# A change to a kernel

A Trainium2 kernel in raw Bass. Each change is traced through the code before it is run; then its result is given, and at the end why.

## The inputs

From the reference program:

~~~python
kernel_name = 'mk_xattn_ffn_d1_seqx_r8_f5f931'
~~~

The reference program's inputs, by name, type and shape:

~~~text
x: float32 [4, 512, 128]
ctx_1024: float32 [4, 77, 128]
L0_xattn_w_q: float32 [128, 128]
L0_xattn_b_q: float32 [128]
L0_xattn_w_kv: float32 [128, 256]
L0_xattn_b_kv: float32 [256]
L0_xattn_w_out: float32 [128, 128]
L0_xattn_b_out: float32 [128]
L0_ffn_gate_w: float32 [8, 128]
L0_ffn_gate_b: float32 [8]
L0_ffn_w1: float32 [8, 128, 176]
L0_ffn_b1: float32 [8, 176]
L0_ffn_w3: float32 [8, 128, 176]
L0_ffn_b3: float32 [8, 176]
L0_ffn_w2: float32 [8, 176, 128]
L0_ffn_b2: float32 [8, 128]
L0_ffn_sw1: float32 [128, 176]
L0_ffn_sb1: float32 [176]
L0_ffn_sw3: float32 [128, 176]
L0_ffn_sb3: float32 [176]
L0_ffn_sw2: float32 [176, 128]
L0_ffn_sb2: float32 [128]
~~~

## The kernel

This version passes the check below. Parts that the changes do not touch are left out, as marked.

~~~python
from contextlib import ExitStack
import concourse.bass as bass
from concourse import mybir
from concourse.alu_op_type import AluOpType as ALU
B, S, D, Z = 4, 512, 128, 77
HEADS, HD = 16, 8
E, HID = 8, 176
P = 128
NT = S // P
HZ = HEADS * Z
NZC = -(-HZ // P)
HZP = NZC * P
HALF = HZ // 2
QUART = HZ // 4
VC = HD + 1
VW_W = HEADS * VC
WIN_HEADS = 11
NFC = -(-(E + 1) * HID // P)
NEC = E * HID // P
FP = NFC * P
BANK = 512
EPS = 1e-5
MASK = 1e12
GW = 96
# ... lines 25 to 27 left out
C_ID, C_HM, C_TRI, C_ZM, C_LT = 0, P, P + HEADS, P + HEADS + Z, P + HEADS + Z + NZC * HEADS
C_END = C_LT + E * E
V_BQ, V_BK, V_BV, V_B1, V_B3 = 0, 1, 2, 3, 3 + NFC
V_BO = V_B3 + NFC
V_GB = V_BO + D
V_END = V_GB + E
def build(nc, x, ctx_t, ctx_rep, w_q, w_kv, w_out, gate_wt, w1, w3, w2, b2, vecs, consts, sel_rows, out):
# ... lines 35 to 38 left out
    with st:
        def sb(name, cols, dt=f32):
            return st.enter_context(nc.sbuf_tensor(name, [P, cols], dt))
        def bank(name, n=1):
            return st.enter_context(nc.psum_tensor(name, [P, n * BANK], f32))
        def sem(name):
            return st.enter_context(nc.semaphore(name))
        x_all = sb("x_all", B * S)
        xb_all = sb("xb_all", B * S)
        ctx_sb = sb("ctx_sb", B * Z)
        rep_cur = sb("rep_cur", REP)
        wq_sb = sb("wq_sb", D)
        wkv_sb = sb("wkv_sb", 2 * D)
        wo_sb = sb("wo_sb", D)
        gw_sb = sb("gw_sb", GW)
        cst = sb("cst", C_END)
        vec = sb("vec", V_END)
# ... lines 56 to 62 stand in the diff
        b2_st = sb("b2_st", D, f32r)
        sel = sb("sel", NEC * P, f32r)
# ... lines 65 to 70 stand in the diff
        nmr2 = sb("nmr2", NT)
# ... lines 72 to 78 stand in the diff
        pt = [sb(f"pt{i}", HZP) for i in range(2)]
        rden = sb("rden", 2 * HEADS)
        ao = sb("ao", S)
        aot = sb("aot", S)
        x1 = sb("x1", S)
        x2t = sb("x2t", S)
        x2t_hi, x2t_lo = sb("x2t_hi", S, f32r), sb("x2t_lo", S, f32r)
        gmax, gsum, grec = sb("gmax", NT), sb("gsum", NT), sb("grec", NT)
# ... lines 87 to 92 stand in the diff
        p_sb = [sb(f"p_sb{i}", S) for i in range(2)]
        t_sb = [sb(f"t_sb{i}", S) for i in range(2)]
        rb_sb = sb("rb_sb", S)
        pr_sb = [sb(f"pr_sb{i}", S) for i in range(2)]
        h_sb = [sb(f"h_sb{i}", S) for i in range(4)]
        h_hi = [sb(f"h_hi{i}", S, f32r) for i in range(3)]
        h_lo = [sb(f"h_lo{i}", S, f32r) for i in range(3)]
        y_sb = sb("y_sb", S)
        ps_lg = bank("ps_lg", 2)
        ps_t = bank("ps_t")
        ps_m = bank("ps_m")
        ps_u, ps_v = bank("ps_u"), bank("ps_v")
        ps_rby = bank("ps_rby", 2)
        ps_rb = ps_rby[:, 0:BANK]
        ps_y = ps_rby[:, BANK:2 * BANK]
        ident = cst[:, C_ID:C_ID + P]
        bq, bk, bv = (vec[:, v:v + 1] for v in (V_BQ, V_BK, V_BV))
        vw4 = vw[:, :].rearrange("p (c h v) -> p c h v", c=NZC, h=HEADS)
        rw3 = rw[:, :].rearrange("p (t n) -> p t n", t=NT)
        def tile_of(ap, t):
            return ap[:, t * P:(t + 1) * P]
        def turn_bank(f, g):
            return ps_t if f is not None else (ps_t, ps_u, ps_v)[g]
        def lg_banks(f, half):
            return ps_rby if f is None and half % 2 else ps_lg
        def group(g):
            return range(4 * g, min(4 * g + 4, NZC))
        def routed(n):
            return CHUNKS[n] < NEC
        NSH = NFC - NEC
        def h_slot(n):
# ... lines 124 to 129 stand in the diff
        kv_in = sem("kv_in")
        attn_in, wo_in = sem("attn_in"), sem("wo_in")
# ... lines 132 to 138 stand in the diff
        ln2_stats, ln2_mv, ln2_eps, ln2_rstd = (sem(n) for n in ("ln2_stats", "ln2_mv", "ln2_eps", "ln2_rstd"))
# ... lines 140 to 147 stand in the diff
        pt_ps_ready, pt_moved = sem("pt_ps_ready"), sem("pt_moved")
        av_ready, rden_ready, ao_ready = sem("av_ready"), sem("rden_ready"), sem("ao_ready")
# ... lines 150 to 164 stand in the diff
            with engine.Fori(1, B) as a:
                body(a, a - 1)
            body(None, B - 1)
        block = st.enter_context(nc.Block())
        @block.sync
        def _(sp):
            sp.dma_start(x_all[:, 0:S], x[0, :, :]).then_inc(x0_in, 16)
# ... lines 172 to 174 left out
            sp.dma_start(cst[:, :], consts).then_inc(attn_in, 16)
            sp.dma_start(wq_sb[:, :], w_q).then_inc(attn_in, 16)
            sp.dma_start(rep_cur[:, :], ctx_rep[:, 0:REP]).then_inc(attn_in, 16)
            sp.dma_start(x_all[:, S:B * S].rearrange("p (b n) -> p b n", b=B - 1),
                         x[1:B, :, :].rearrange("b p n -> p b n")).then_inc(x_in, 16)
            sp.dma_start(wo_sb[:, :], w_out).then_inc(wo_in, 16)
            sp.dma_start(w1_sb[:, 0:(E + 1) * HID], w1).then_inc(ffn_in, 16)
            sp.dma_start(w3_sb[:, 0:(E + 1) * HID], w3).then_inc(ffn_in, 16)
            sp.dma_start(w2_sb[:, 0:FP - D], w2[:, 0:FP - D]).then_inc(ffn_in, 16)
            last = (E + 1) * HID - (NFC - 1) * P
            sp.wait_ge(pads, 5)
            sp.dma_start(w2_sb[0:last, FP - D:FP], w2[0:last, FP - D:FP]).then_inc(ffn_in, 16)
            sp.dma_start(gw_sb[:, 0:E], gate_wt).then_inc(ffn_in, 16)
            for q in range(3):
                sp.dma_start(b2_sb[32 * q:32 * q + E + 1, :], b2).then_inc(ffn_in, 16)
            for q in range(2):
                sp.dma_start(sel_sb[32 * q:32 * q + E, :], sel_rows).then_inc(ffn_in, 16)
            def fetch(b):
                sp.wait_ge(vp_ready, 3 * b)
                sp.dma_start(rep_cur[:, :], ctx_rep[:, bass.ds(b * REP, REP)]).then_inc(rep_in, 16)
                sp.wait_ge(ln1_done, B * NT)
                sp.wait_ge(xt_ps_ready, b)
                sp.dma_start(xn1[:, :], x_all[:, bass.ds(b * S, S)]).then_inc(xn1_in, 16)
            def store(b):
                sp.wait_ge(y_moved, b + 2)
# ... lines 200 to 208 left out
        def _(pool):
            pool.memset(mhalf[:, :], -0.5).then_inc(pads, 1)
            for pad in (w2_sb[:, FP - D:FP], b2_sb[:, :], sel_sb[:, :], gw_sb[:, :], w1_sb[:, (E + 1) * HID:FP],
# ... lines 212 to 218 stand in the diff
            def keys(a):
                pool.wait_ge(mx_ready, 2 * NT * a + 1)
                for kb, k in ((kb_hi, k_hi), (kb_lo, k_lo)):
                    pool.tensor_tensor(kb[:, :].rearrange("p (h z) -> p h z", h=HEADS),
# ... lines 223 to 228 stand in the diff
                pool.wait_ge(xb_ready, 1)
                pool.tensor_tensor(b2_st[third, :], b2_sb[third, :], b2_st[third, :].bitcast(f32), ALU.subtract).then_inc(w_split, 1)
                pool.wait_ge(w_split, 1)
                for i, (lo, w, hi) in enumerate(((w1_lo, w1_sb, w1_hi), (w3_lo, w3_sb, w3_hi), (w2_lo, w2_sb, w2_hi))):
                    pool.wait_ge(w_his, 2 + i)
                    pool.tensor_tensor(lo[:, :], w[:, :], hi[:, :].bitcast(f32), ALU.subtract).then_inc(w_split, 1)
            def multiply(f, n):
# ... lines 236 to 242 stand in the diff
                pool.wait_ge(down_done, k + 1)
                pool.tensor_tensor(h_lo[n % 3][:, :], h_sb[h_slot(n)][:, :], h_hi[n % 3][:, :].bitcast(f32),
                                   ALU.subtract).then_inc(h_lo_ready, 1)
            def body(a, f):
                if f is None:
                    pool.wait_ge(ln1_eps, 1)
                    rstd_step(rstd1[:, 0:NT], veps1[:, 0:NT]).then_inc(ln1_rstd, 1)
                    pool.wait_ge(attn_in, 16 * N_ATTN_IN)
# ... lines 251 to 256 stand in the diff
                    pool.tensor_tensor(xb_all[:, :].rearrange("p (t d) -> p t d", d=D),
                                       x_all[:, :].rearrange("p (t d) -> p t d", d=D),
                                       vec[:, V_BO:V_BO + D].unsqueeze(1).broadcast_to([P, B * NT, D]),
# ... lines 260 to 263 left out
                for n in range(NFC):
                    if n == T0 + NT + 2 and a is not None:
                        pool.wait_ge(ln2_eps, a + 1)
                        rstd_step(rstd2[:, :], veps2[:, :]).then_inc(ln2_rstd, 1)
                    if f is not None and n in SPLIT:
                        lower(f, n)
                    if f is not None and n in AIDED:
                        multiply(f, n)
            pipeline(pool, body)
        @block.scalar
        def _(act):
            for s, credit in ((pt_moved, 1), (u_moved, 1), (y_moved, 1), (out_done, 16)):
                act.sem_inc(s, credit)
            act.wait_ge(k_proj, 1)
            act.activation(k_f[:, :], ps_t[:, 0:B * Z], ACT.Identity, bias=bk).then_inc(k_bias, 1)
            def halve():
                act.wait_ge(ffn_in, 16 * N_FFN_IN)
                act.wait_ge(pads, N_PADS)
                act.activation(w2_sb[:, NEC * P:FP], w2_sb[:, NEC * P:FP], ACT.Copy, scale=0.5).then_inc(w2_half, 1)
            def normalise_2(a, tiles):
                act.wait_ge(ln2_shift, a + 1)
# ... lines 285 to 296 stand in the diff
                act.wait_ge(lg_sub, a * 2 * NT + half + 2)
                act.activation(part, part, ACT.Exp).then_inc(exp_done, 1)
            def move_pt(a, t, g, f):
                cols = min(BANK, HZP - g * BANK)
# ... lines 301 to 303 left out
                act.activation(pt[t % 2][:, g * BANK:g * BANK + cols], turn_bank(f, g)[:, 0:cols], ACT.Copy).then_inc(pt_moved, 1)
            def move_aot(a):
                act.wait_ge(aot_ps_ready, a + 1)
                act.activation(aot[:, :], ps_t[:, :], ACT.Identity, bias=bv).then_inc(aot_ready, 1)
            def move_x2(a):
                act.wait_ge(x2_ps_ready, a + 1)
                act.activation(x2t[:, :], ps_t[:, :], ACT.Copy).then_inc(x2_ready, 1)
            def x2_upper(f):
                act.wait_ge(x2_ps_ready, f + 1)
                act.wait_ge(v_ready, f * NFC + 1)
                act.activation(x2t_hi[:, :], ps_t[:, :], ACT.Copy).then_inc(x2_hi_ready, 1)
# ... lines 315 to 323 stand in the diff
                act.wait_ge(p_ready, k + 1)
                act.activation(u_sb[n % 2][:, :], ps_u[:, :], ACT.Identity, bias=vec[:, V_B1 + c:V_B1 + c + 1]) \
                    .then_inc(u_moved, 1)
            def move_rb(f, n):
                if n not in AIDED:
# ... lines 329 to 335 stand in the diff
                act.activation(t_sb[n % 2][:, :], p_sb[n % 2][:, :], ACT.Tanh, scale=0.5).then_inc(t_ready, 1)
            def upper(f, n):
                if n not in SPLIT:
                    return
                k = f * NFC + n
                act.wait_ge(h_ready, k + 1)
                act.wait_ge(down_done, k + 1)
                act.activation(h_hi[n % 3][:, :], h_sb[h_slot(n)][:, :], ACT.Copy).then_inc(h_hi_ready, 1)
            def move_y(f):
                act.wait_ge(down_done, f * NFC + NFC + 3)
                act.wait_ge(out_done, 16 * f + 16)
                act.activation(y_sb[:, :], ps_y[:, :], ACT.Copy).then_inc(y_moved, 1)
# ... lines 348 to 369 stand in the diff
                    if at and t == NT + 3:
                        normalise_2(a, range(0, 2))
                    if at and 0 <= t < NT:
                        move_pt(a, t, 2, f)
                    if at and n == NFC - 1:
# ... lines 375 to 380 left out
                    if at and -1 <= t < NT - 1:
                        exps(a, 2 * t + 3)
# ... lines 383 to 388 left out
                if ff:
                    move_y(f)
# ... lines 391 to 397 stand in the diff
                    dve.wait_ge(ffn_in, 16 * N_FFN_IN)
                    dve.tensor_copy(b2_st[:, :], b2_sb[:, :]).then_inc(w_his, 1)
                if i == 2:
                    dve.wait_ge(w2_half, 1)
                hi, w = ((w1_hi, w1_sb), (w3_hi, w3_sb), (w2_hi, w2_sb), (sel, sel_sb))[i]
                dve.tensor_copy(hi[:, :], w[:, :]).then_inc(w_his, 1)
            def stats1_step(tiles):
                for t in tiles:
                    dve.bn_stats(stats1[:, 6 * t:6 * t + 6], tile_of(x_all, t)).then_inc(ln1_stats, 1)
# ... lines 407 to 414 left out
            def normalise1(part, tiles):
                dve.wait_ge(ln1_rstd, part + 1)
                if part == 1:
                    dve.wait_ge(xb_ready, 1)
# ... lines 419 to 439 stand in the diff
                dst = lg[t % 2][:, g * HALF:(g + 1) * HALF].rearrange("p (a h z) -> p a h z", a=2, z=Z)
                m = mx[:, g * 8:g * 8 + 8].rearrange("p (a h) -> p a h", a=2)
                src = lg_banks(f, half)[:, :].rearrange("p (a n) -> p a n", a=2)[:, :, 0:QUART].rearrange("p a (h z) -> p a h z", z=Z)
                dve.wait_ge(lg_ready, k + 1)
# ... lines 444 to 455 stand in the diff
            def normalise(a, pr):
                src = ps_m[:, 0:2 * VW_W].rearrange("p (t h v) -> p t h v", t=2, v=VC)
                rd = rden[:, :].rearrange("p (t h) -> p t h", t=2)
                dve.wait_ge(av_ready, a * NT + 2 * pr + 2)
                dve.reciprocal(rd, src[:, :, :, HD]).then_inc(rden_ready, 1)
                dve.wait_ge(rden_ready, 2 * a + pr + 1)
                dve.tensor_tensor(ao[:, 2 * pr * P:2 * (pr + 1) * P].rearrange("p (t h v) -> p t h v", t=2, v=HD),
                                  src[:, :, :, 0:HD], rd.unsqueeze(3).broadcast_to([P, 2, HEADS, HD]),
                                  ALU.mult).then_inc(ao_ready, 1)
            def residual(a):
                dve.wait_ge(proj_ready, a + 1)
                dve.wait_ge(xb_ready, 1)
                dve.tensor_tensor(x1[:, :], ps_m[:, :], xb_all[:, bass.ds(a * S, S)], ALU.add).then_inc(x1_ready, 1)
            def stats2_step(a):
                dve.wait_ge(x1_ready, a + 1)
                for t in range(NT):
                    dve.bn_stats(stats2[:, 6 * t:6 * t + 6], tile_of(x1, t)).then_inc(ln2_stats, 1)
# ... lines 473 to 480 left out
            def shift2(a):
                dve.wait_ge(ln2_rstd, a + 1)
                dve.scalar_tensor_tensor(nmr2[:, :], mv2[:, :].rearrange("p (t s) -> p t s", s=2)[:, :, 0], -1.0,
                                         rstd2[:, :], ALU.mult, ALU.mult).then_inc(ln2_shift, 1)
# ... lines 485 to 491 stand in the diff
            def per_token(ap):
                return ap[:, :].unsqueeze(2).broadcast_to([P, NT, E])
            def tok(ap):
                return ap[:, :].rearrange("p (t e) -> p t e", t=NT)
            def router_scores(f):
                scores = ps_m[:, 0:NT * GW].rearrange("p (t n) -> p t n", t=NT)[:, :, 0:E]
                dve.wait_ge(gate_ready, f + 1)
                link(f, 1, dve.tensor_reduce(gmax[:, :], scores, AX, ALU.max))
                dve.tensor_tensor(tok(ge), scores, per_token(gmax), ALU.subtract).then_inc(gsub_ready, 1)
            def router_softmax(f):
                dve.wait_ge(gexp_ready, f + 1)
                link(f, 2, dve.tensor_reduce(gsum[:, :], tok(ge), AX, ALU.add))
                link(f, 3, dve.reciprocal(grec[:, :], gsum[:, :]))
                link(f, 4, dve.tensor_tensor(tok(gs), tok(ge), per_token(grec), ALU.mult))
                link(f, 5, dve.tensor_tensor(tok(gbias), tok(gs),
                                             vec[:, V_GB:V_GB + E].unsqueeze(1).broadcast_to([P, NT, E]), ALU.add))
            def router_compare(f):
                mine = tok(gbias).unsqueeze(3).broadcast_to([P, NT, E, E])
                others = tok(gbias).unsqueeze(2).broadcast_to([P, NT, E, E])
                dve.tensor_tensor(cgt[:, :].rearrange("p (t e f) -> p t e f", e=E, f=E), others, mine, ALU.is_gt)
                last = dve.tensor_tensor(ceq[:, :].rearrange("p (t e f) -> p t e f", e=E, f=E), others, mine, ALU.is_equal)
                last.then_inc(gchain, 1)
            def router_choose(f):
                dve.wait_ge(gchain, f * LINKS + 6)
                eqt = ceq[:, :].rearrange("p (t n) -> p t n", t=NT)
                link(f, 7, dve.tensor_tensor(eqt, eqt, cst[:, C_LT:C_LT + E * E].unsqueeze(1).broadcast_to([P, NT, E * E]), ALU.mult))
                link(f, 8, dve.tensor_tensor(cgt[:, :], cgt[:, :], ceq[:, :], ALU.add))
# ... lines 519 to 531 stand in the diff
                dve.wait_ge(u_moved, k + 2)
                if n >= 2:
                    dve.wait_ge(t_ready, k - 1)
                    if not routed(n - 2):
                        dve.wait_ge(h_ready, k - 1)
# ... lines 537 to 543 stand in the diff
                    dve.wait_ge(rb_ready, e + 1)
# ... lines 545 to 552 stand in the diff
                dve.scalar_tensor_tensor(h_sb[h_slot(n)][:, :], t_sb[n % 2][:, :], 1.0, src[:, :],
                                         ALU.add, ALU.mult).then_inc(h_ready, 1)
            def body(a, f):
                at, ff = a is not None, f is not None
                if not ff:
# ... lines 558 to 561 left out
                    dve.wait_ge(k_bias, 1)
                    dve.tensor_copy(k_hi[:, :], k_f[:, :]).then_inc(k_split, 1)
# ... lines 564 to 580 stand in the diff
                        normalise(a, 0)
                    if at and t == NT:
# ... lines 583 to 587 left out
                    if ff and n >= 4:
                        multiply(f, n - 1)
# ... lines 590 to 597 left out
                        q_lower(a)
                    if at and not ff and n == 1:
# ... lines 600 to 621 stand in the diff
                    if at and 0 <= t < NT - 1:
                        logits(a, 2 * t + 3, f)
# ... lines 624 to 631 left out
                        stats1_step(range(t * NT, t * NT + NT))
                    if not ff and t == B - 1:
# ... lines 634 to 643 stand in the diff
                    p_step(a, 0)
            pipeline(dve, body)
        @block.tensor
        def _(pe):
            pe.sem_inc(v_ready, 1)
            def three(dst, hi, lo, mhi, mlo, start=True, stop=True):
                pe.matmul(dst, hi, mhi, start=start, stop=False)
                pe.matmul(dst, hi, mlo, start=False, stop=False)
                return pe.matmul(dst, lo, mhi, start=False, stop=stop)
            def transposes(src):
                for t in range(NT):
                    last = pe.transpose(tile_of(ps_t, t), tile_of(src, t), ident)
                return last
            pe.wait_ge(kv_in, 16 * N_KV_IN)
            pe.matmul(ps_t[:, 0:B * Z], wkv_sb[:, 0:D], ctx_sb[:, :], start=True, stop=True).then_inc(k_proj, 1)
            pe.wait_ge(k_bias, 1)
            def turn_x(a):
                if type(a) is int:
                    pe.wait_ge(attn_in, 16 * N_ATTN_IN)
                    pe.wait_ge(ln1_done, NT)
                else:
# ... lines 665 to 690 stand in the diff
                    last = pe.matmul(tile_of(dst, c - 4 * g), rep_cur[:, o:o + P], wkv_sb[:, D:2 * D], start=True, stop=True)
                last.then_inc(vp_ready, 1)
            def logits(a, half, f):
# ... lines 694 to 699 left out
                if f is not None:
                    pe.wait_ge(lg_sub, k + 1)
                elif half >= 2:
                    pe.wait_ge(lg_sub, k)
                for i in range(2):
                    cols = slice(g * HALF + i * QUART, g * HALF + (i + 1) * QUART)
                    last = three(lg_banks(f, half)[:, i * BANK:i * BANK + QUART], tile_of(q_hi, t), tile_of(q_lo, t), kb_hi[:, cols], kb_lo[:, cols])
                last.then_inc(lg_ready, 1)
            def turn_probs(a, t, g, f):
                k = a * 3 * NT + 3 * t + g
# ... lines 710 to 716 stand in the diff
                    pe.wait_ge(pt_moved, k - 1)
                for c in group(g):
                    last = pe.transpose(tile_of(turn_bank(f, g), c - 4 * g), tile_of(lg[t % 2], c), ident)
                last.then_inc(pt_ps_ready, 1)
            def weigh(a, t):
                pe.wait_ge(pt_moved, a * 3 * NT + 3 * t + 4)
                if t == 0:
                    pe.wait_ge(vw_ready, 3 * a + 4)
                    pe.wait_ge(ones_ready, 1)
# ... lines 726 to 728 left out
                for c in range(NZC):
                    w0 = 0 if c == 0 else min(c * P // Z, HEADS - WIN_HEADS) * VC
                    w1_ = VW_W if c == 0 else w0 + WIN_HEADS * VC
                    last = pe.matmul(ps_m[:, o + w0:o + w1_], tile_of(pt[t % 2], c),
                                     vw[:, c * VW_W + w0:c * VW_W + w1_], start=(c == 0), stop=(c == NZC - 1))
                last.then_inc(av_ready, 1)
# ... lines 735 to 737 left out
            def project(a):
                pe.wait_ge(aot_ready, a + 1)
                pe.wait_ge(wo_in, 16)
                for t in range(NT):
                    last = pe.matmul(tile_of(ps_m, t), tile_of(aot, t), wo_sb[:, :], start=True, stop=True)
                last.then_inc(proj_ready, 1)
# ... lines 744 to 746 left out
            def router(a):
                pe.wait_ge(x2_ready, a + 1)
                pe.wait_ge(ffn_in, 16 * N_FFN_IN)
                for t in range(NT):
                    last = pe.matmul(ps_m[:, t * GW:(t + 1) * GW], tile_of(x2t, t), gw_sb[:, :], start=True, stop=True)
                last.then_inc(gate_ready, 1)
            def up_u(f, n):
                k, c = f * NFC + n, CHUNKS[n]
                pe.wait_ge(u_moved, k + 1)
                three(ps_u[:, :], tile_of(w1_hi, c), tile_of(w1_lo, c), x2t_hi[:, :], x2t_lo[:, :]).then_inc(u_ready, 1)
            def up_v(f, n):
                k, c = f * NFC + n, CHUNKS[n]
                pe.wait_ge(p_ready, k + 2)
                three(ps_v[:, :], tile_of(w3_hi, c), tile_of(w3_lo, c), x2t_hi[:, :], x2t_lo[:, :]).then_inc(v_ready, 1)
            def spread(f, n):
# ... lines 762 to 788 stand in the diff
                if at:
                    turn_x(a)
                for n in range(1, NFC):
# ... lines 792 to 794 left out
                    if ff and n == 1:
                        up_v(f, n)
# ... lines 797 to 800 left out
                    if at and n == 1:
                        values(a, 0, f)
                    if at and n == 2:
                        values(a, 1, f)
                    if ff and n == 2:
                        up_v(f, n)
                    if ff and n == 3:
                        turn_rw(a, f)
                    if ff and at and n == 3:
# ... lines 810 to 820 stand in the diff
                        values(a, 2, f)
                        logits(a, 1, f)
                    if at and 0 <= t < NT:
                        turn_probs(a, t, 0, f)
# ... lines 825 to 841 stand in the diff
                        logits(a, 2 * t + 3, f)
                    if at and 0 <= t < NT:
# ... lines 844 to 846 left out
                if ff:
                    spread(f, NFC - 1)
                    down(f, NFC - 3)
                if at:
# ... lines 851 to 855 left out
                    up_v(a, 0)
                if ff:
                    down(f, NFC - 2)
                    down(f, NFC - 1, stop=True)
# ... lines 860 to 885 left out
        np.eye(P, dtype=f),
# ... lines 887 to 905 left out
~~~

## The check

Each version is built for the chip and then run in the instruction-level simulator with its race detector on. The run must end, and the outputs must be finite and agree with the reference within bounds. A version can fail by a data race, a semaphore race, a deadlock, NaN or inf, wrong values, a read of memory that it has not written, or a refusal by the build. The simulator fills memory that was never written with NaN and refuses most reads of bytes that still belong to an earlier tile.

## Change 1, to the kernel above

~~~diff
--- before.py
+++ after.py
@@ -56,7 +56,6 @@
         w1_sb, w3_sb, w2_sb = sb("w1_sb", FP), sb("w3_sb", FP), sb("w2_sb", FP)
         b2_sb = sb("b2_sb", D)
         sel_sb = sb("sel_sb", NEC * P)
-        wq_hi, wq_lo = sb("wq_hi", D, f32r), sb("wq_lo", D, f32r)
         w1_hi, w1_lo = sb("w1_hi", FP, f32r), sb("w1_lo", FP, f32r)
         w3_hi, w3_lo = sb("w3_hi", FP, f32r), sb("w3_lo", FP, f32r)
         w2_hi, w2_lo = sb("w2_hi", FP, f32r), sb("w2_lo", FP, f32r)
@@ -65,6 +64,7 @@
         k_f = sb("k_f", B * Z)
         k_hi, k_lo = sb("k_hi", B * Z, f32r), sb("k_lo", B * Z, f32r)
         kb_hi, kb_lo = sb("kb_hi", HZ, f32r), sb("kb_lo", HZ, f32r)
+        v_sb = sb("v_sb", HZP)
         vw = sb("vw", NZC * VW_W)
         stats1, mv1, veps1, rstd1 = sb("stats1", B * NT * 6), sb("mv1", B * NT * 2), sb("veps1", B * NT), sb("rstd1", B * NT)
         stats2, mv2, veps2, rstd2 = sb("stats2", NT * 6), sb("mv2", NT * 2), sb("veps2", NT), sb("rstd2", NT)
@@ -72,7 +72,7 @@
         mhalf = sb("mhalf", B * NT)
         spare = sb("spare", 1)
         xn1, xn2 = sb("xn1", S), sb("xn2", S)
-        xt_hi, xt_lo = sb("xt_hi", S, f32r), sb("xt_lo", S, f32r)
+        xt = sb("xt", S)
         q_hi, q_lo = sb("q_hi", S, f32r), sb("q_lo", S, f32r)
         lg = [sb(f"lg{i}", HZP) for i in range(2)]
         mx = sb("mx", 2 * HEADS)
@@ -87,6 +87,7 @@
         ge, gs, gbias = sb("ge", NT * E), sb("gs", NT * E), sb("gbias", NT * E)
         cgt, ceq = sb("cgt", NT * E * E), sb("ceq", NT * E * E)
         rank, chosen = sb("rank", NT * E), sb("chosen", NT * E)
+        rw_hi = sb("rw_hi", NT * E, f32r)
         rw = sb("rw", NT * P)
         rwt = sb("rwt", S, f32r)
         u_sb = [sb(f"u_sb{i}", S) for i in range(2)]
@@ -124,6 +125,7 @@
             return n % 3 if n else 3
         SPLIT = list(range(3, 8))
         AIDED = [2, 8, 9, 10, 11]
+        ALONE = [n for n in range(NFC) if routed(n) and n not in AIDED]
         def before(chunks, n):
             return sum(1 for i in chunks if i < n)
         x0_in, x_in = sem("x0_in"), sem("x_in")
@@ -132,7 +134,7 @@
         ffn_in = sem("ffn_in")
         out_done = sem("out_done")
         pads = sem("pads")
-        wq_split, k_proj, k_bias, k_split = sem("wq_split"), sem("k_proj"), sem("k_bias"), sem("k_split")
+        k_proj, k_bias, k_split = sem("k_proj"), sem("k_bias"), sem("k_split")
         ones_ready, xb_ready = sem("ones_ready"), sem("xb_ready")
         w2_half, w_his, w_split = sem("w2_half"), sem("w_his"), sem("w_split")
         ln1_stats, ln1_mv, ln1_eps, ln1_rstd = (sem(n) for n in ("ln1_stats", "ln1_mv", "ln1_eps", "ln1_rstd"))
@@ -140,8 +142,8 @@
         ln1_done, ln2_shift = sem("ln1_done"), sem("ln2_shift")
         xn2_ready = sem("xn2_ready")
         kb_ready, rep_in, xn1_in = sem("kb_ready"), sem("rep_in"), sem("xn1_in")
-        vp_ready, vw_ready = sem("vp_ready"), sem("vw_ready")
-        xt_ps_ready, xt_hi_ready, xt_lo_ready = sem("xt_ps_ready"), sem("xt_hi_ready"), sem("xt_lo_ready")
+        vp_ready, v_moved, vw_ready = sem("vp_ready"), sem("v_moved"), sem("vw_ready")
+        xt_ps_ready, xt_ready = sem("xt_ps_ready"), sem("xt_ready")
         q_ps_ready, q_hi_ready, q_lo_ready = sem("q_ps_ready"), sem("q_hi_ready"), sem("q_lo_ready")
         lg_ready, lg_masked, exp_done = sem("lg_ready"), sem("lg_masked"), sem("exp_done")
         mx_ready, lg_sub = sem("mx_ready"), sem("lg_sub")
@@ -150,15 +152,15 @@
         aot_ps_ready, aot_ready, proj_ready, x1_ready = (sem(n) for n in ("aot_ps_ready", "aot_ready", "proj_ready", "x1_ready"))
         x2_ps_ready, x2_ready, x2_hi_ready, x2_lo_ready = (sem(n) for n in ("x2_ps_ready", "x2_ready", "x2_hi_ready", "x2_lo_ready"))
         gate_ready, gchain, gexp_ready, gsub_ready = sem("gate_ready"), sem("gchain"), sem("gexp_ready"), sem("gsub_ready")
-        rw_ready, rwt_ps_ready, rwt_hi_ready, rwt_ready = (sem(n) for n in ("rw_ready", "rwt_ps_ready", "rwt_hi_ready", "rwt_ready"))
+        rw_ready, rwt_ps_ready, rwt_ready = (sem(n) for n in ("rw_ready", "rwt_ps_ready", "rwt_ready"))
         u_ready, u_moved = sem("u_ready"), sem("u_moved")
         v_ready, p_ready = sem("v_ready"), sem("p_ready")
         t_ready, rb_ready, pr_ready, h_ready = sem("t_ready"), sem("rb_ready"), sem("pr_ready"), sem("h_ready")
         h_hi_ready = sem("h_hi_ready")
-        h_lo_ready, rb_moved = sem("h_lo_ready"), sem("rb_moved")
+        h_lo_ready, rb_moved, pr_aided = sem("h_lo_ready"), sem("rb_moved"), sem("pr_aided")
         down_done = sem("down_done")
         y_moved = sem("y_moved")
-        N_KV_IN, N_ATTN_IN, N_FFN_IN, N_PADS = 3, 3, 10, 13
+        N_KV_IN, N_ATTN_IN, N_FFN_IN, N_PADS = 3, 3, 10, 12
         T0 = 4
         def pipeline(engine, body):
             body(0, None)
@@ -212,7 +214,7 @@
                         w3_sb[:, (E + 1) * HID:FP], lg[0][:, HZ:HZP], lg[1][:, HZ:HZP], rw[:, :]):
                 pool.memset(pad, 0.0).then_inc(pads, 1)
             pool.wait_ge(pads, 10)
-            for q in range(3):
+            for q in (0, 2):
                 pool.memset(rw3[:, :, 32 * q + E:32 * q + E + 1], 1.0).then_inc(pads, 1)
             def rstd_step(out_, in_):
                 return pool.tensor_tensor(out_, in_, mhalf[:, 0:in_.shape[1]], ALU.pow)
@@ -223,6 +225,16 @@
                                        k[:, bass.ds(a * Z, Z)].bitcast(f32).unsqueeze(1).broadcast_to([P, HEADS, Z]),
                                        cst[:, C_HM:C_HM + HEADS].unsqueeze(2).broadcast_to([P, HEADS, Z]),
                                        ALU.mult).then_inc(kb_ready, 1)
+            def values(a, g):
+                c0, n = group(g)[0], len(group(g))
+                pool.wait_ge(v_moved, 3 * a + g + 1)
+                if type(a) is int:
+                    pool.wait_ge(ones_ready, 1)
+                pool.tensor_tensor(vw4[:, c0:c0 + n, :, 0:HD],
+                                   v_sb[:, c0 * P:(c0 + n) * P].rearrange("p (c h v) -> p c h v", c=n, v=HD),
+                                   cst[:, C_ZM + c0 * HEADS:C_ZM + (c0 + n) * HEADS]
+                                   .rearrange("p (c h) -> p c h", c=n).unsqueeze(3).broadcast_to([P, n, HEADS, HD]),
+                                   ALU.mult).then_inc(vw_ready, 1)
             def weights():
                 third = slice(64, 96)
                 pool.wait_ge(w_his, 1)
@@ -236,7 +248,7 @@
                 pool.wait_ge(p_ready, f * NFC + n + 3)
                 pool.wait_ge(rb_moved, f * len(AIDED) + before(AIDED, n) + 2)
                 pool.wait_ge(h_ready, f * NFC + n - 1)
-                pool.tensor_tensor(pr_sb[n % 2][:, :], rb_sb[:, :], p_sb[n % 2][:, :], ALU.mult).then_inc(pr_ready, 1)
+                pool.tensor_tensor(pr_sb[n % 2][:, :], rb_sb[:, :], p_sb[n % 2][:, :], ALU.mult).then_inc(pr_aided, 1)
             def lower(f, n):
                 k = f * NFC + n
                 pool.wait_ge(h_hi_ready, f * len(SPLIT) + before(SPLIT, n) + 1)
@@ -251,6 +263,8 @@
                     pool.wait_ge(k_split, 2)
                 if a is not None:
                     keys(a)
+                    for g in range(3):
+                        values(a, g)
                 if f is None:
                     pool.wait_ge(x_in, 16)
                     pool.wait_ge(x0_in, 16)
@@ -285,12 +299,17 @@
                 for t in tiles:
                     act.activation(tile_of(xn2, t), tile_of(x1, t), ACT.Identity,
                                    bias=nmr2[:, t:t + 1], scale=rstd2[:, t:t + 1]).then_inc(xn2_ready, 1)
-            def xt_upper(a):
+            def move_xt(a):
                 act.wait_ge(xt_ps_ready, a + 1)
-                act.activation(xt_hi[:, :], ps_t[:, :], ACT.Copy).then_inc(xt_hi_ready, 1)
+                act.activation(xt[:, :], ps_t[:, :], ACT.Copy).then_inc(xt_ready, 1)
             def q_upper(a):
                 act.wait_ge(q_ps_ready, a + 1)
                 act.activation(q_hi[:, :], ps_m[:, :], ACT.Identity, bias=bq).then_inc(q_hi_ready, 1)
+            def move_values(a, g):
+                n = len(group(g)) * P
+                act.wait_ge(vp_ready, 3 * a + g + 1)
+                act.wait_ge(vw_ready, 3 * a + 1)
+                act.activation(v_sb[:, g * BANK:g * BANK + n], (ps_m if g == 1 else ps_t)[:, 0:n], ACT.Copy).then_inc(v_moved, 1)
             def exps(a, half):
                 t, g = divmod(half, 2)
                 part = lg[t % 2][:, g * HALF:(g + 1) * HALF]
@@ -315,9 +334,9 @@
             def router_exp(f):
                 act.wait_ge(gsub_ready, f + 1)
                 act.activation(ge[:, :], ge[:, :], ACT.Exp).then_inc(gexp_ready, 1)
-            def rwt_upper(f):
+            def move_rwt(f):
                 act.wait_ge(rwt_ps_ready, f + 1)
-                act.activation(rwt[:, :], ps_t[:, :], ACT.Copy).then_inc(rwt_hi_ready, 1)
+                act.activation(rwt[:, :], ps_t[:, :], ACT.Copy).then_inc(rwt_ready, 1)
             def u_step(f, n):
                 k, c = f * NFC + n, CHUNKS[n]
                 act.wait_ge(u_ready, k + 1)
@@ -329,7 +348,7 @@
                     return
                 e = f * NEC + n - NSH
                 act.wait_ge(rb_ready, e + 1)
-                act.wait_ge(pr_ready, e + 1)
+                act.wait_ge(pr_aided, f * len(AIDED) + before(AIDED, n) + 1)
                 act.activation(rb_sb[:, :], ps_rb[:, :], ACT.Copy).then_inc(rb_moved, 1)
             def tanh_step(f, n):
                 act.wait_ge(p_ready, f * NFC + n + 3)
@@ -348,22 +367,29 @@
             def body(a, f):
                 at, ff = a is not None, f is not None
                 if at:
-                    xt_upper(a)
+                    move_xt(a)
                 for n in range(1, NFC):
                     t = n - T0
                     if ff:
                         u_step(f, n)
                     if at and n == 1:
                         q_upper(a)
+                        if not ff:
+                            exps(a, 0)
+                        move_values(a, 0)
+                    if at and n == 2:
+                        move_values(a, 1)
                     if at and 0 <= t < NT:
                         move_pt(a, t, 0, f)
                         move_pt(a, t, 1, f)
                     if ff and n == 3:
-                        rwt_upper(f)
+                        move_rwt(f)
+                    if at and n == 3:
+                        move_values(a, 2)
                     if ff:
                         upper(f, n - 1)
                         move_rb(f, n - 1)
-                    if at and -1 <= t < NT - 1:
+                    if at and -1 <= t < NT - 1 and (ff or t >= 0):
                         exps(a, 2 * t + 2)
                     if at and t == NT:
                         move_aot(a)
@@ -391,7 +417,7 @@
             pipeline(act, body)
         @block.vector
         def _(dve):
-            for s, credit in ((lg_sub, 1), (mx_ready, 1), (vw_ready, 1), (p_ready, 2), (pr_ready, 1), (down_done, 3), (rb_moved, 1)):
+            for s, credit in ((lg_sub, 1), (mx_ready, 1), (vw_ready, 1), (p_ready, 2), (pr_ready, 1), (down_done, 3), (rb_moved, 1), (pr_aided, 1)):
                 dve.sem_inc(s, credit)
             def weights(i):
                 if i == 0:
@@ -419,21 +445,10 @@
                 for t in tiles:
                     dve.tensor_scalar(tile_of(xn1 if part == 0 else x_all, t), tile_of(x_all, t), mv1[:, 2 * t:2 * t + 1],
                                       rstd1[:, t:t + 1], ALU.subtract, ALU.mult).then_inc(ln1_done, 1)
-            def xt_lower(a):
-                dve.wait_ge(xt_hi_ready, a + 1)
-                dve.tensor_tensor(xt_lo[:, :], ps_t[:, :], xt_hi[:, :].bitcast(f32), ALU.subtract).then_inc(xt_lo_ready, 1)
             def q_lower(a):
                 dve.wait_ge(q_hi_ready, a + 1)
                 dve.scalar_tensor_tensor(q_lo[:, :], ps_m[:, :], bq, q_hi[:, :].bitcast(f32),
                                          ALU.add, ALU.subtract).then_inc(q_lo_ready, 1)
-            def values(a, g):
-                c0, n = group(g)[0], len(group(g))
-                dve.wait_ge(vp_ready, 3 * a + g + 1)
-                dve.tensor_tensor(vw4[:, c0:c0 + n, :, 0:HD],
-                                  (ps_m if g == 1 else ps_t)[:, 0:n * P].rearrange("p (c h v) -> p c h v", c=n, v=HD),
-                                  cst[:, C_ZM + c0 * HEADS:C_ZM + (c0 + n) * HEADS]
-                                  .rearrange("p (c h) -> p c h", c=n).unsqueeze(3).broadcast_to([P, n, HEADS, HD]),
-                                  ALU.mult).then_inc(vw_ready, 1)
             def logits(a, half, f):
                 t, g = divmod(half, 2)
                 k = a * 2 * NT + half
@@ -444,12 +459,10 @@
                 if half >= 4:
                     dve.wait_ge(pt_ps_ready, a * 3 * NT + 3 * (t - 1))
                 if t == 0:
-                    for i in range(2):
-                        dve.tensor_tensor(dst[:, i], src[:, i],
-                                          cst[:, C_TRI:C_TRI + Z].unsqueeze(1).broadcast_to([P, 4, Z]),
-                                          ALU.subtract).then_inc(lg_masked, 1)
+                    dve.tensor_tensor(dst, src, cst[:, C_TRI:C_TRI + Z].unsqueeze(1).unsqueeze(1).broadcast_to([P, 2, 4, Z]),
+                                      ALU.subtract).then_inc(lg_masked, 1)
                     src = dst
-                    dve.wait_ge(lg_masked, 4 * a + 2 * g + 2)
+                    dve.wait_ge(lg_masked, 2 * a + g + 1)
                 dve.tensor_reduce(m, src, AX, ALU.max).then_inc(mx_ready, 1)
                 dve.wait_ge(mx_ready, k + 2)
                 dve.tensor_tensor(dst, src, m.unsqueeze(3).broadcast_to([P, 2, 4, Z]), ALU.subtract).then_inc(lg_sub, 1)
@@ -485,7 +498,7 @@
             def x2_lower(f):
                 dve.wait_ge(x2_hi_ready, f + 1)
                 dve.tensor_tensor(x2t_lo[:, :], ps_t[:, :], x2t_hi[:, :].bitcast(f32), ALU.subtract).then_inc(x2_lo_ready, 1)
-            LINKS = 11
+            LINKS = 12
             def link(f, i, ins):
                 ins.then_inc(gchain, 1)
                 dve.wait_ge(gchain, f * LINKS + i)
@@ -519,13 +532,11 @@
                 link(f, 9, dve.tensor_reduce(rank[:, :], cgt[:, :].rearrange("p (n f) -> p n f", f=E), AX, ALU.add))
                 link(f, 10, dve.tensor_scalar(chosen[:, :], rank[:, :], 2.0, None, ALU.is_lt))
                 link(f, 11, dve.tensor_tensor(tok(gs), tok(gs), tok(chosen), ALU.mult))
-                for q in range(3):
-                    last = dve.tensor_copy(rw3[:, :, 32 * q:32 * q + E], tok(gs))
-                last.then_inc(rw_ready, 1)
-            def rwt_lower(f):
-                dve.wait_ge(rwt_hi_ready, f + 1)
-                dve.tensor_tensor(rwt[32:64, :], ps_t[32:64, :], rwt[32:64, :].bitcast(f32),
-                                  ALU.subtract).then_inc(rwt_ready, 1)
+                link(f, 12, dve.tensor_copy(rw_hi[:, :], gs[:, :]))
+                hi = tok(rw_hi).bitcast(f32)
+                dve.tensor_copy(rw3[:, :, 0:E], hi)
+                dve.tensor_copy(rw3[:, :, 64:64 + E], hi)
+                dve.tensor_tensor(rw3[:, :, 32:32 + E], tok(gs), hi, ALU.subtract).then_inc(rw_ready, 1)
             def p_step(f, n):
                 k, c = f * NFC + n, CHUNKS[n]
                 dve.wait_ge(v_ready, k + 2)
@@ -537,7 +548,7 @@
                 dve.scalar_tensor_tensor(p_sb[n % 2][:, :], ps_v[:, :], vec[:, V_B3 + c:V_B3 + c + 1],
                                          u_sb[n % 2][:, :], ALU.add, ALU.mult).then_inc(p_ready, 1)
             def multiply(f, n):
-                if routed(n) and n not in AIDED:
+                if n in ALONE:
                     k, e = f * NFC + n, f * NEC + n - NSH
                     dve.wait_ge(h_ready, k - 1)
                     dve.wait_ge(p_ready, k + 3)
@@ -545,8 +556,11 @@
                     dve.tensor_tensor(pr_sb[n % 2][:, :], ps_rb[:, :], p_sb[n % 2][:, :], ALU.mult).then_inc(pr_ready, 1)
             def gate(f, n):
                 k, src = f * NFC + n, p_sb[n % 2]
+                if n in ALONE:
+                    dve.wait_ge(pr_ready, f * len(ALONE) + before(ALONE, n) + 2)
+                if n in AIDED:
+                    dve.wait_ge(pr_aided, f * len(AIDED) + before(AIDED, n) + 2)
                 if routed(n):
-                    dve.wait_ge(pr_ready, f * NEC + n - NSH + 2)
                     src = pr_sb[n % 2]
                 dve.wait_ge(t_ready, k + 1)
                 dve.wait_ge(down_done, k + 1)
@@ -564,17 +578,12 @@
                     dve.wait_ge(k_split, 1)
                     dve.tensor_tensor(k_lo[:, :], k_f[:, :], k_hi[:, :].bitcast(f32), ALU.subtract).then_inc(k_split, 1)
                     dve.wait_ge(attn_in, 16 * N_ATTN_IN)
-                    dve.tensor_copy(wq_hi[:, :], wq_sb[:, :]).then_inc(wq_split, 1)
-                    dve.wait_ge(wq_split, 1)
-                    dve.tensor_tensor(wq_lo[:, :], wq_sb[:, :], wq_hi[:, :].bitcast(f32), ALU.subtract).then_inc(wq_split, 1)
                     dve.wait_ge(pads, N_PADS)
                     dve.tensor_copy(vw4[:, :, :, HD], cst[:, C_ZM:C_ZM + NZC * HEADS].rearrange("p (c h) -> p c h", c=NZC)) \
                         .then_inc(ones_ready, 1)
                 if ff:
                     router_softmax(f)
                     gate(f, 0)
-                if at:
-                    xt_lower(a)
                 for n in range(1, NFC):
                     t = n - T0
                     if at and t == 2:
@@ -600,22 +609,19 @@
                         logits(a, 0, f)
                     if ff and n == 1:
                         router_choose(f)
-                    if at and n == 2:
-                        values(a, 0)
                     if ff and n == 2:
                         p_step(f, n)
-                    if at and n == 2:
-                        values(a, 1)
                     if ff and n == 2:
                         gate(f, 1)
-                    if ff and n == 3:
-                        rwt_lower(f)
                     if ff and n >= 3:
                         p_step(f, n)
+                    if ff and n == NFC - 1:
+                        multiply(f, n)
+                    if at and n == NFC - 1:
+                        x2_lower(a)
                     if at and ff and n == 3:
                         logits(a, 0, f)
                     if at and n == 3:
-                        values(a, 2)
                         logits(a, 1, f)
                     if ff and n >= 3 and n - 1 not in SPLIT:
                         gate(f, n - 1)
@@ -634,10 +640,7 @@
                         ln1(range(NT, B * NT))
                     if not ff and n == T0 + NT + 2:
                         normalise1(1, range(NT, B * NT))
-                if at:
-                    x2_lower(a)
                 if ff:
-                    multiply(f, NFC - 1)
                     gate(f, NFC - 1)
                 if at:
                     router_scores(a)
@@ -665,26 +668,22 @@
                     pe.wait_ge(xn1_in, 16 * a)
                 transposes(xn1).then_inc(xt_ps_ready, 1)
             def queries(a, f):
-                pe.wait_ge(xt_hi_ready, a + 1)
-                pe.wait_ge(xt_lo_ready, a + 1)
-                if f is None:
-                    pe.wait_ge(wq_split, 2)
-                else:
+                pe.wait_ge(xt_ready, a + 1)
+                if f is not None:
                     pe.wait_ge(gsub_ready, f + 1)
-                three(ps_m[:, :], wq_hi[:, :], wq_lo[:, :], xt_hi[:, :], xt_lo[:, :]).then_inc(q_ps_ready, 1)
+                pe.matmul(ps_m[:, :], wq_sb[:, :], xt[:, :], start=True, stop=True).then_inc(q_ps_ready, 1)
             def values(a, g, f):
                 if g == 0:
                     if type(a) is not int:
                         pe.wait_ge(rep_in, 16 * a)
-                    pe.wait_ge(xt_hi_ready, a + 1)
-                    pe.wait_ge(xt_lo_ready, a + 1)
+                    pe.wait_ge(xt_ready, a + 1)
                 elif g == 1:
                     pe.wait_ge(q_hi_ready, a + 1)
                     pe.wait_ge(q_lo_ready, a + 1)
                 elif f is not None:
                     pe.wait_ge(rwt_ready, f + 1)
                 else:
-                    pe.wait_ge(vw_ready, 3 * a + 2)
+                    pe.wait_ge(v_moved, 3 * a + 1)
                 dst = ps_m if g == 1 else ps_t
                 for c in group(g):
                     o = c * P % Z
@@ -710,7 +709,7 @@
                 if g == 0:
                     pe.wait_ge(exp_done, a * 2 * NT + 2 * t + 2)
                     if t == 0:
-                        pe.wait_ge(vw_ready, 3 * a + 4)
+                        pe.wait_ge(v_moved, 3 * a + 3)
                 if f is not None:
                     pe.wait_ge(pt_moved, k + 1)
                 elif t > 0:
@@ -762,27 +761,28 @@
                 if n - 1 in AIDED:
                     pe.wait_ge(rb_moved, f * len(AIDED) + before(AIDED, n - 1) + 2)
                 else:
-                    pe.wait_ge(pr_ready, f * NEC + n - NSH + 1)
+                    pe.wait_ge(pr_ready, f * len(ALONE) + before(ALONE, n) + 1)
                 pe.matmul(ps_rb[:, :], tile_of(sel, CHUNKS[n]), rwt[:, :], start=True, stop=True).then_inc(rb_ready, 1)
-            def down(f, n, stop=False):
+            def down(f, n, start=False, stop=False):
                 c = CHUNKS[n]
+                if start:
+                    pe.wait_ge(y_moved, f + 1)
                 if n in SPLIT:
                     pe.wait_ge(h_lo_ready, f * len(SPLIT) + before(SPLIT, n) + 1)
                 else:
                     pe.wait_ge(h_ready, f * NFC + n + 1)
-                    return pe.matmul(ps_y[:, :], tile_of(w2_sb, c), h_sb[h_slot(n)][:, :], start=False, stop=stop).then_inc(down_done, 1)
+                    return pe.matmul(ps_y[:, :], tile_of(w2_sb, c), h_sb[h_slot(n)][:, :], start=start, stop=stop).then_inc(down_done, 1)
                 return three(ps_y[:, :], tile_of(w2_hi, c), tile_of(w2_lo, c), h_hi[n % 3][:, :], h_lo[n % 3][:, :],
-                             start=False, stop=stop).then_inc(down_done, 1)
-            def start_y(f):
+                             start=start, stop=stop).then_inc(down_done, 1)
+            def bias_and_residual(f):
                 pe.wait_ge(rwt_ready, f + 1)
-                pe.wait_ge(y_moved, f + 1)
-                pe.matmul(ps_y[:, :], b2_st[:, :], rwt[:, :], start=True, stop=False)
+                pe.matmul(ps_y[:, :], b2_st[:, :], rwt[:, :], start=False, stop=False)
                 for t in range(NT):
                     pe.matmul(tile_of(ps_y, t), tile_of(x1, t), ident, start=False, stop=False)
             def turn_rw(a, f):
                 pe.wait_ge(rw_ready, f + 1)
                 if a is not None:
-                    pe.wait_ge(vw_ready, 3 * a + 2)
+                    pe.wait_ge(v_moved, 3 * a + 1)
                 transposes(rw).then_inc(rwt_ps_ready, 1)
             def body(a, f):
                 at, ff = a is not None, f is not None
@@ -810,11 +810,10 @@
                         logits(a, 0, f)
                     if ff and n == 3:
                         up_v(f, n)
-                        start_y(f)
+                        down(f, 0, start=True)
+                        bias_and_residual(f)
                     if ff and n >= 3:
                         spread(f, n - 1)
-                    if ff and n in (3, 4):
-                        down(f, n - 3)
                     if ff and n == 4:
                         up_v(f, n)
                     if at and n == 3:
@@ -825,17 +824,17 @@
                     if at and 0 <= t < NT - 1:
                         logits(a, 2 * t + 2, f)
                     if ff and t == NT - 1:
-                        down(f, n - 3)
+                        up_v(f, n)
                     if at and 0 <= t < NT:
                         turn_probs(a, t, 1, f)
-                    if ff and n > 4 and t != NT - 1:
+                    if ff and n >= 4:
                         down(f, n - 3)
                     if at and t == NT + 1:
                         project(a)
+                    if ff and n > 4 and t != NT - 1:
+                        up_v(f, n)
                     if at and n == NFC - 1:
                         turn_x2(a)
-                    if ff and n > 4:
-                        up_v(f, n)
                     if at and 0 <= t < NT:
                         turn_probs(a, t, 2, f)
                     if at and 0 <= t < NT - 1:
~~~

### Trace

**1. Hunks in order.**
- SBUF: `wq_hi/wq_lo` go, `v_sb` (1280 columns) comes, `xt_hi/xt_lo` become `xt`, `rw_hi` (32) comes.
- `ALONE` list. Semaphores `wq_split`, the `xt_*` split pair and `rwt_hi_ready` go; `v_moved`, `xt_ready`, `pr_aided` come. `N_PADS` 13 to 12.
- Pool: ones columns for q in (0, 2); new `values`; `multiply` raises `pr_aided`.
- ACT: `move_xt`, `move_values`, `move_rwt`; `move_rb` waits `pr_aided`; the first `exps(a, 0)` moves to n=1 when no FFN runs.
- DVE: `pr_aided` credit; `xt_lower`, `values`, `rwt_lower`, the wq split go; one mask instruction; `LINKS` 12; the router makes hi/lo; `gate` waits split; `multiply(12)` and `x2_lower` move into n=12.
- PE: plain fp32 queries; `v_moved` waits; `spread` counts `ALONE`; `down(0)` opens ps_y; `down` and `up_v` reordered.

**2. Space.** Growth is 5120+128−1024−2048 = 2176 bytes. Columns summed: through `vec` 5826 with REP taken as 204 (the largest `c*P % Z` is 76, plus 128); raw weights, b2, sel to 12354; splits, `b2_st`, `sel` to 23874; k, kb, `v_sb`, `vw` to 29982; statistics through `spare` 30203; xn, `xt`, q 32763; lg, mx, pt, rden 37947; ao to `x2t_lo` 41019; router buffers with `rw_hi` 41735; rw, rwt, u 43783; the rest 52999. That is 211,996 bytes against about 212,800 (about 208 KiB), the usable size the Trainium skill gives on its SBUF page. REP itself is left out; about 800 bytes remain for what it holds beyond 204 and for padding. It fits on the printed sizes.

**3. Pads.** One for `mhalf`, nine in the list, two ones columns: 12 = `N_PADS`. The inner wait of 10 is still right.

**4. Router hi/lo.** Links 1 to 5, `last` of the compare as 6, then 7 to 12: twelve increments, `LINKS = 12`, and `f * LINKS + 6` holds. `rw_hi` is written at link 12 and read after its wait. rw blocks 0 and 64 hold hi, block 32 holds lo, whose ones column is now 0. With `b2_st` hi, hi, lo (third = 64..96) the sum is hi·hi + lo·hi + hi·lo, bias weight 1 + 0 plus its low part. `sel` covers rows 0 and 32 only, giving hi + lo. The numbers agree with the old ones.

Does removing `rwt_lower` free rw too soon? rw of f+1 is written after `gate_ready`, raised by `router`, later on PE than `turn_rw`; matmuls complete in program order. `move_rwt` waits `rwt_ps_ready`, after every PE read of the earlier rwt. Both are ordered.

**5. Values path.** PE fills ps_t, ps_m, ps_t; ACT copies to `v_sb[:, g*512...]`, widths 512, 512, 256 = 1280; Pool multiplies SBUF by SBUF, so GpSimd never meets PSUM. Shapes are [P, n, 16, 8], three free dims, as in `router_compare` on DVE.

`v_sb` reuse: `vw_ready >= 3a+1`, credit 1 plus three per trip, so all of trip a−1's Pool reads are done. For a=0 only the credit can meet it, since Pool's first increment needs `v_moved`.

vw reuse: Pool waits `v_moved` of trip a, after `vp_ready`, after `weigh` of a−1 on PE. cst and the ones column: Pool has waited `attn_in` and `ones_ready`. `weigh` waits 3a+4, credit and all three groups.

**6. ps_t and ps_m reuse.** `turn_rw` waits `v_moved >= 3a+1` (group 0 copied). Group 2 waits the same without f, `rwt_ready` with f. `turn_probs` t=0 waits 3a+3. Group 1's ps_m is next written by `weigh`, behind `vw_ready`. No pair is left unordered.

**7. Does Pool's new block at the body's head deadlock?** Pool waits `v_moved = 3a+3`, raised by ACT at n=3 after `u_step(3)`. PE's `values(a, 2)` follows `up_v(3)`, `down(0)`, `bias_and_residual`, `spread(2)`. Those need `p_step(2)`, `gate(0)`, `rwt_ready`, and `pr_ready >= 6f+1`, none from Pool in this trip beyond keys. `move_rb(2)` comes after `move_values(2)` and Pool's `multiply(2)` after its values; `spread(3)`, which needs `move_rb(2)`, is at n=4. No cycle. In the first trip `exps(a, 0)` before `move_values(0)` needs keys, `q_upper` (just before it) and `q_lower`. PE's no-FFN `logits(a, 0)` lies in left-out lines; the printed lines after `values(a, 0)` leave no place for it.

**8. Counts of pr.** The routed positions come from left-out CHUNKS; `n - NSH` implies 2..12, so `ALONE` = 3..7, 12. `spread(2)` waits 6f+1 (previous `multiply(12)`, or the credit); `spread(4)` 6f+2; `spread(8)` 6f+6; after aided chunks `rb_moved` rules. `gate(12)` waits 6f+7 = credit + 6. `move_rb(2)` waits `pr_aided` 5f+1, `move_rb(11)` 5f+5 (Pool finished chunk 10); only Pool reads `rb_sb`. `gate(2)` waits 5f+2 and `gate(11)` 5f+6. All met.

**9. Mask.** One instruction over [P, 2, 4, Z], the shape of the existing subtraction. Increments are one per half, two per trip: wait 2a+g+1 gives 1, 2, 3, 4. Exact.

**10. n=12 on DVE.** `multiply(12)` waits `rb_ready` from `spread(12)`, which PE issues only after its n=12 loop body. Could that body need DVE work after `multiply(12)`? It holds `spread(11)`, `down(9)` (`gate(9)`, DVE n=10), `up_v(12)` (`p_step(11)`), `turn_x2` (ACT's xn2). ACT's n=12 waits on DVE and Pool are `p_step(10)`, `pr_aided` from chunk 10 and, in `tanh_step(12)`, `p_step(12)`; `normalise_2` at n=11 already requires `ln2_shift` before `u_step(12)`, so that shift precedes `p_step(12)`. `spread(12)` needs `rb_moved(11)`, available. `x2_lower` then follows `x2_upper`, which waits `v_ready >= 13a+1`: every `up_v` has finished with x2t. `gate(11)` and `gate(12)` need downs through 9 at most. No cycle.

**11. Down and up_v coverage.** `up_v` runs at 1, 2, 3, 4, then 5, 6, 8..12 late and 7 before `turn_probs(.., 1)`: once each. `down`: 0 at n=3, n−3 for 4..12, then 10, 11, 12. `gate(n-1)` at loop n needs `down(n-4)`, from PE loop n−1. `down(1)` now waits behind `turn_probs(0, 1)`, which needs only `move_pt(0, 0)`, ahead of ACT's `upper`. Opening ps_y by `down(0, start=True)` writes all 512 columns and 128 partitions with `first_mm`; everything later accumulates. `spread(2)` still follows the `rwt_ready` wait.

**12. Queries.** `wq_sb` is covered by `attn_in` in `turn_x`; both operands are fp32. `xt` is rewritten only after `xt_ps_ready` of the next trip, past the old matmul.

**13. Weighing.** No fault was met. The riskiest access is Pool's write of vw and read of `v_sb`, closed by `pool.wait_ge(v_moved, 3 * a + g + 1)` and `act.wait_ge(vw_ready, 3 * a + 1)`. The remaining doubts are the left-out lines and the tight SBUF total. The forecast is a pass.

Verdict before the run: it passes the check (chance of passing: 87 in 100).

### Result

The version passed the check.

## Why change 1 passed

A near version failed with a semaphore race:

~~~text
SemaphoreRace: DVE (I-1312) waits for semaphore $169 pr_ready >= 11, which can be met by Pool (I-276) (incremented it to 11) and also by DVE (I-1307) (incremented it to 12): on hardware the wait may pass after either.
~~~

From that version to this one:

~~~diff
--- before.py
+++ after.py
@@ -126,4 +126,5 @@
         SPLIT = list(range(3, 8))
         AIDED = [2, 8, 9, 10, 11]
+        ALONE = [n for n in range(NFC) if routed(n) and n not in AIDED]
         def before(chunks, n):
             return sum(1 for i in chunks if i < n)
@@ -157,5 +158,5 @@
         t_ready, rb_ready, pr_ready, h_ready = sem("t_ready"), sem("rb_ready"), sem("pr_ready"), sem("h_ready")
         h_hi_ready = sem("h_hi_ready")
-        h_lo_ready, rb_moved = sem("h_lo_ready"), sem("rb_moved")
+        h_lo_ready, rb_moved, pr_aided = sem("h_lo_ready"), sem("rb_moved"), sem("pr_aided")
         down_done = sem("down_done")
         y_moved = sem("y_moved")
@@ -248,5 +249,5 @@
                 pool.wait_ge(rb_moved, f * len(AIDED) + before(AIDED, n) + 2)
                 pool.wait_ge(h_ready, f * NFC + n - 1)
-                pool.tensor_tensor(pr_sb[n % 2][:, :], rb_sb[:, :], p_sb[n % 2][:, :], ALU.mult).then_inc(pr_ready, 1)
+                pool.tensor_tensor(pr_sb[n % 2][:, :], rb_sb[:, :], p_sb[n % 2][:, :], ALU.mult).then_inc(pr_aided, 1)
             def lower(f, n):
                 k = f * NFC + n
@@ -348,5 +349,5 @@
                 e = f * NEC + n - NSH
                 act.wait_ge(rb_ready, e + 1)
-                act.wait_ge(pr_ready, e + 1)
+                act.wait_ge(pr_aided, f * len(AIDED) + before(AIDED, n) + 1)
                 act.activation(rb_sb[:, :], ps_rb[:, :], ACT.Copy).then_inc(rb_moved, 1)
             def tanh_step(f, n):
@@ -417,5 +418,5 @@
         @block.vector
         def _(dve):
-            for s, credit in ((lg_sub, 1), (mx_ready, 1), (vw_ready, 1), (p_ready, 2), (pr_ready, 1), (down_done, 3), (rb_moved, 1)):
+            for s, credit in ((lg_sub, 1), (mx_ready, 1), (vw_ready, 1), (p_ready, 2), (pr_ready, 1), (down_done, 3), (rb_moved, 1), (pr_aided, 1)):
                 dve.sem_inc(s, credit)
             def weights(i):
@@ -548,5 +549,5 @@
                                          u_sb[n % 2][:, :], ALU.add, ALU.mult).then_inc(p_ready, 1)
             def multiply(f, n):
-                if routed(n) and n not in AIDED:
+                if n in ALONE:
                     k, e = f * NFC + n, f * NEC + n - NSH
                     dve.wait_ge(h_ready, k - 1)
@@ -556,6 +557,9 @@
             def gate(f, n):
                 k, src = f * NFC + n, p_sb[n % 2]
+                if n in ALONE:
+                    dve.wait_ge(pr_ready, f * len(ALONE) + before(ALONE, n) + 2)
+                if n in AIDED:
+                    dve.wait_ge(pr_aided, f * len(AIDED) + before(AIDED, n) + 2)
                 if routed(n):
-                    dve.wait_ge(pr_ready, f * NEC + n - NSH + 2)
                     src = pr_sb[n % 2]
                 dve.wait_ge(t_ready, k + 1)
@@ -758,5 +762,5 @@
                     pe.wait_ge(rb_moved, f * len(AIDED) + before(AIDED, n - 1) + 2)
                 else:
-                    pe.wait_ge(pr_ready, f * NEC + n - NSH + 1)
+                    pe.wait_ge(pr_ready, f * len(ALONE) + before(ALONE, n) + 1)
                 pe.matmul(ps_rb[:, :], tile_of(sel, CHUNKS[n]), rwt[:, :], start=True, stop=True).then_inc(rb_ready, 1)
             def down(f, n, start=False, stop=False):
~~~

The likeliest break was the count of gated products. NFC = 13 and NEC = 11, so NSH = 2. The change moves `multiply(f, n)` for chunk 12 into the n = 12 trip, ahead of `gate(f, n - 1)`, which is `gate(11)`.

In the near version both Pool and DVE raised `pr_ready`. `gate(11)` at f = 0 waits 0 + 11 − 2 + 2 = 11: credit 1 plus ten products, the last being Pool's chunk 11. DVE's chunk 12 is the eleventh product. The message fits: Pool to 11, DVE to 12, wait >= 11; I-1307 is likely `multiply(12)` and I-1312 the wait of `gate(11)`. Nothing orders the two: `spread(12)` waits `rb_moved`, ACT's copy of chunk 11, not Pool's product.

The rule, from the message: a wait that increments of two engines can meet may pass after either, when the increment it did not count is ordered neither after the wait nor after the increments it counted. So `gate(11)` could read `pr_sb[1]` before Pool finished.

Here Pool raises `pr_aided`, and `pr_ready` is DVE's alone. `gate(11)` waits `before(AIDED, n) + 2` = 4 + 2 = 6: credit plus five Pool products. The waits in `move_rb` and `spread` are recounted to match.

The kernel before the change shared `pr_ready` safely because `multiply(f, NFC - 1)` stood after the loop, hence after `gate(11)`.

The trace in hindsight. The forecast was right. Step 8 came nearest: its counts for `ALONE` and `AIDED` recount correctly. It checked only that each wait is met, not that no unordered increment of another engine can meet it, and step 10 examined the moved `multiply(12)` only for a cycle. Step 13 named Pool's `vw` and `v_sb` as the riskiest access, so the near version's danger was not stated.



Step 2 took REP as 204, step 7 placed PE's first `logits` from unprinted lines, and steps 8 and 10 rested on unprinted CHUNKS and ACT lines. The pass settles, for build and simulator, the tight SBUF total and the absence of a deadlock. It settles nothing about a chip.

To carry over. When a product is hoisted ahead of a wait on a semaphore that two engines raise, check whether the hoisted increment can stand in for the other engine's, and not only whether the count is reached.
